# A change to a kernel

A Trainium2 kernel in raw Bass. Each change is traced through the code before it is run; then its result is given, and at the end why.

## The inputs

The reference program's inputs, by name, type and shape:

~~~text
x: float32 [6250, 128]
src: int32 [106250]
dst: int32 [106250]
edge_attr_128: float32 [106250, 128]
edge_weight: float32 [106250]
L0_gnn_W1: float32 [3, 128, 128]
L0_gnn_b1: float32 [3, 128]
L0_gnn_g1: float32 [3, 128]
L0_gnn_be1: float32 [3, 128]
L0_gnn_W2: float32 [3, 128, 128]
L0_gnn_b2: float32 [3, 128]
L0_gnn_gbn: float32 [2, 128]
L0_gnn_bbn: float32 [2, 128]
L1_gnn_W1: float32 [128, 128]
L1_gnn_b1: float32 [128]
L1_gnn_W2: float32 [128, 128]
L1_gnn_b2: float32 [128]
L2_gnn_W_l: float32 [128, 128]
L2_gnn_b_l: float32 [128]
L2_gnn_W_r: float32 [128, 128]
L2_gnn_gamma: float32 [128]
L2_gnn_beta: float32 [128]
L3_gnn_W_pool: float32 [128, 128]
L3_gnn_b_pool: float32 [128]
L3_gnn_W1_self: float32 [128, 128]
L3_gnn_W1_neigh: float32 [128, 128]
L3_gnn_b1: float32 [128]
L3_gnn_W2_self: float32 [128, 128]
L3_gnn_W2_neigh: float32 [128, 128]
L3_gnn_b2: float32 [128]
~~~

## The kernel

This version passes the check below. Parts that the changes do not touch are left out, as marked.

~~~python
import numpy as np
from contextlib import ExitStack
import concourse.bass as bass
from concourse import mybir
N = 6250
E = 106250
D = 128
GT = 8
G = 2 * -(-E // (2 * 128 * GT))
T = G * GT
EP = T * 128
GE = GT * 128
W = 128
NR = N + 150
BLK = 625
NBLK = N // BLK
TN = 125
TPB = BLK // TN
BIG = 3.0e38
CHUNK = -(-N // (G // 2))
# ... lines 21 to 23 left out
SUBJ = 5
# ... lines 25 to 27 left out
HALF = 375
TW = SUBJ * BLK
WIN = 5
NHI = N // TN
KEYS = WIN * NHI
NWIN = BLK // WIN
NSLICE = 2 * NBLK
SLICE_AT = (0, HALF)
SLICE_W = (HALF, BLK - HALF)
SLICE_TILES = (HALF // TN, TPB - HALF // TN)
# ... lines 38 to 49 stand in the diff
NWP = 2
DONE_AT = tuple(11 + 21 * (c // 2) + 11 * (c % 2) for c in range(NBLK - 1)) + (G,)
PART_AT = {DONE_AT[c] + 2 + d: c * NBLK + d for c in range(NBLK - 1) for d in range(NBLK)}
ZPARTS = 5
ZBUILT = 7
# ... lines 55 to 57 left out
HALO = 63
HL = T // 2
HWIDE = HL + 2 * HALO
# ... lines 61 to 64 left out
def build_program(nc, a, out):
    F32, I32, BF16, U8 = mybir.dt.float32, mybir.dt.int32, mybir.dt.bfloat16, mybir.dt.uint8
    ALU, ACT, AX = mybir.AluOpType, mybir.ActivationFunctionType, mybir.AxisListType
    ctx = ExitStack()
    with ctx:
        def sb(name, shape, dt=F32):
            return ctx.enter_context(nc.sbuf_tensor(name, shape, dt))
        def sem(name):
            return ctx.enter_context(nc.semaphore(name))
# ... lines 74 to 87 left out
        X, CX = sb_with("X", ([128, N],), "CX")
        PAN = sb("PAN", [128, 6400])
        at_b = -(-nc.sbuf_base // 32) * 32
        BB, CB = sb_with("BB", ([128, 6400],), "CB")
# ... lines 92 to 97 left out
        AA = sb("AA", [128, 6400])
# ... lines 99 to 107 left out
        XP2 = XP2F[:, :].bitcast(BF16)
# ... lines 109 to 128 stand in the diff
        ident = sb("ident", [128, 128])
        iota = sb("iota", [128, W])
        ones = sb("ones", [128, 128])
# ... lines 132 to 136 left out
        spare = sb("spare", [128, T])
        win_base = sb("win_base", [128, NBLK])
        win_n = sb("win_n", [128, NBLK])
        win_at = sb("win_at", [128, NBLK], I32)
        firsts = sb("firsts", [128, T], BF16)
# ... lines 142 to 158 left out
        weights = sb("weights", [128, len(wnames), 128])
        vnames = list(VECTORS)
        vectors = sb("vectors", [128, len(vnames)])
# ... lines 162 to 174 left out
        x_rows = BB[0:TN, :].rearrange("p (j f) -> p j f", f=D)
# ... lines 176 to 191 left out
        row_pen = DEG[0:G, 4688:4688 + GE]
# ... lines 193 to 207 stand in the diff
        share_at = spare[:, :].bitcast(I32)
        share = dst_f
        half_dst, half_src = (DEG[:, j * 2 * HWIDE:(j + 1) * 2 * HWIDE].bitcast(I32) for j in range(2))
        half_w, half_key, half_tmp = (BB[:, past + j * 2 * HWIDE:past + (j + 1) * 2 * HWIDE] for j in range(3))
        share_junk = half_tmp.bitcast(BF16)
# ... lines 213 to 215 left out
        lo_spare = spare[:, :]
        share_lo, share_hi = src_f[:, 0:T], ew[:, 0:T]
        left = [AA[:, b * 640:(b + 1) * 640].rearrange("p (j f) -> p j f", f=D) for b in range(2)]
        PS = ctx.enter_context(nc.psum_tensor("PS", [128, 4096], F32))
# ... lines 220 to 227 left out
        slice_ps = [PS[:, 512 * h:512 * h + SLICE_W[h]] for h in range(2)]
        turn_ps = [PS[:, 1024 * (m + 1):1024 * (m + 2)].bitcast(BF16).rearrange("p (b x) -> p b x", b=2)[:, :, 0:640]
# ... lines 230 to 236 stand in the diff
        msg_ps = PS[:, 1024:2048]
        node_ps = PS[:, 512:1024]
# ... lines 239 to 243 left out
        loaded = sem("loaded")
        dve_chain = sem("dve_chain")
        const_ready = sem("const_ready")
# ... lines 247 to 255 left out
        pen_out = sem("pen_out")
# ... lines 257 to 267 stand in the diff
        slice_full = sem("slice_full")
        slice_kept = sem("slice_kept")
        slice_lin = sem("slice_lin")
        slice_done = sem("slice_done")
        counts_out = [sem(f"counts_out{h}") for h in range(2)]
        stage_clear = sem("stage_clear")
        place_chain = sem("place_chain")
        split_chain = sem("split_chain")
        xp_ready = sem("xp_ready")
# ... lines 277 to 290 left out
        blank_built = sem("blank_built")
        blanked = {c: sem(f"blanked{c}") for c in range(ZBUILT, NBLK)}
        shares_blank = sem("shares_blank")
        halves_in = sem("halves_in")
# ... lines 295 to 306 left out
        rows_split = sem("rows_split")
# ... lines 308 to 360 left out
        ss_ready = sem("ss_ready")
        ss_kept = sem("ss_kept")
        rows_full = sem("rows_full")
# ... lines 364 to 377 left out
        tick = sb("tick", [128, 4])
# ... lines 379 to 383 left out
        def bc(col, n):
            return col.to_broadcast([128, n])
# ... lines 386 to 388 left out
        def pool_gather(pool, source):
            for g in range(G):
                if g > 1:
                    pool.wait_ge(rows_weighed, g - 1)
                for k in range(GT):
                    t = g * GT + k
                    nc.gpsimd.indirect_dma_start(
                        out=gbuf[g % 2][:, k, :], out_offset=None, in_=source,
                        in_offset=bass.IndirectOffsetOnAxis(ap=src_i[:, t:t + 1], axis=0),
# ... lines 398 to 403 stand in the diff
            done = sum(on_dve(w) for w in range(v + 1))
# ... lines 405 to 445 left out
        def sp_cast_panels(sp, n):
            for u in range(NBLK * NSUB):
# ... lines 448 to 455 left out
                c, s = divmod(u, NSUB)
                sp.dma_start(panel[v % NPAN], (turned if n == 3 else counts)[c:c + 1, :, s * TW:(s + 1) * TW].rearrange(
# ... lines 458 to 463 stand in the diff
            i -= h * SLICE_PAIRS[0]
            first = NWIN * c + h * SLICE_WINS[0] + 2 * i
            return 2 * c + h, i, first, min(2, SLICE_WINS[h] - 2 * i)
# ... lines 467 to 478 left out
        def ring_free(pe, item):
# ... lines 480 to 483 left out
            else:
                pe.wait_ge(turn_taken, item - 1 - sum(k <= item - 2 for k in lin_items))
# ... lines 486 to 498 stand in the diff
                ring_free(pe, lin_item(k))
                pe.wait_ge(slice_kept, k + 1)
                nc.tensor.matmul(turn_lin_ps[lin_item(k) % 2][:, 0:SLICE_W[h]], wt["L0_W1_0"], A[:, lo:lo + SLICE_W[h]],
                                 start=True, stop=True).then_inc(slice_done, 1)
            def slice_product(k):
                c, h = divmod(k, 2)
# ... lines 505 to 513 stand in the diff
                        nc.tensor.matmul(slice_ps[h], xpart[part][0:TN, j, :], tile[h][0:TN, j, :],
                                         start=(j == 0 and part == 0), stop=False)
                    for q in range(j * SLICE_TILES[h], (j + 1) * SLICE_TILES[h]):
                        t, hi = divmod(q, NHI)
# ... lines 518 to 526 left out
                for t in range(SLICE_TILES[h]):
                    for part in range(3):
                        last = nc.tensor.matmul(slice_ps[h][:, t * TN:(t + 1) * TN],
                                                xpart[part][0:TN, c * TPB + SLICE_AT[h] // TN + t, :],
# ... lines 531 to 544 stand in the diff
                slice_product(k)
            linear(NSLICE - 1)
            pe.wait_ge(slice_lin, NSLICE)
# ... lines 548 to 633 left out
        def act_dense(act, n):
# ... lines 635 to 651 left out
            act.sem_inc(lin_src, NBLK)
            if n == 1:
                blank_slices(act, ZEROS_AT["taken1"])
        def act_split_rows(act, m):
            def block(c):
                act.wait_ge(rows_full, NBLK * m + c + 1)
                if c > 1:
# ... lines 659 to 664 stand in the diff
            for c in range(NBLK):
# ... lines 666 to 670 left out
        def act_build(act):
# ... lines 672 to 698 left out
            def take_turn(k, r):
# ... lines 700 to 705 left out
                to = stage[at % 2][0:TN, m * TURN_HI * TN:(m + 1) * TURN_HI * TN]
                nc.scalar.activation(to.rearrange("p (b k n) -> p b k n", b=2, n=TN),
                                     turn_ps[turn_item(k, r) % 2][0:TN, :, :, 0:TN], ACT.Copy,
# ... lines 709 to 715 stand in the diff
                if k:
# ... lines 717 to 729 left out
            linear(NSLICE - 1)
            act.wait_ge(slice_lin, NSLICE)
# ... lines 732 to 743 stand in the diff
            for dst, src in ((half_dst, a["dst_half"]), (half_src, a["src_half"]), (half_w, a["ew_half"])):
                sp.dma_start(dst, src).then_inc(halves_in, 16)
            for at in range(NBLK * TPB):
                sp.wait_ge(turn_taken, TURNS * (at + 1))
# ... lines 748 to 769 stand in the diff
                pool.wait_ge(pair_kept, pairs_before(k + 1))
# ... lines 771 to 777 stand in the diff
            pool.wait_ge(shares_blank, need)
            pool.value_load(zneed_i[0:1, G - 1:G], min_val=1, max_val=NBLK)
            begun = 0
            for half in range(2):
                if half:
                    for b in range(3):
                        pool.wait_ge(shares_out[b], 16 * ((begun - b + 2) // 3))
                    pool.wait_ge(shares_blank, NBLK)
# ... lines 786 to 797 left out
        def placed_after(dve, ins):
            places[0] += 1
            ins.then_inc(place_chain, 1)
            dve.wait_ge(place_chain, places[0])
        def divided(dve, tmp, of, by, shift):
            tmp_i = tmp[2].bitcast(I32)
            placed_after(dve, nc.vector.tensor_scalar(tmp_i, of, 1.0 / by, shift, ALU.mult, ALU.subtract))
            placed_after(dve, nc.vector.tensor_copy(tmp[0], tmp_i))
            placed_after(dve, nc.vector.scalar_tensor_tensor(out=tmp[1], in0=tmp[0], scalar=-float(by), in1=of,
                                                     op0=ALU.mult, op1=ALU.add))
            placed_after(dve, nc.vector.scalar_tensor_tensor(out=tmp[0], in0=tmp[1], scalar=float(by), in1=tmp[0],
                                                     op0=ALU.is_ge, op1=ALU.add))
            placed_after(dve, nc.vector.scalar_tensor_tensor(out=tmp[1], in0=tmp[0], scalar=-float(by), in1=of,
                                                     op0=ALU.mult, op1=ALU.add))
        def dve_half_weights(dve, h, part):
            def step(n, ins):
                ins.then_inc(half_chain, 1)
                dve.wait_ge(half_chain, 7 * h + n)
            here = slice(h * HWIDE, (h + 1) * HWIDE)
            rest, but_last = slice(h * HWIDE + 1, (h + 1) * HWIDE), slice(h * HWIDE, (h + 1) * HWIDE - 1)
            end = slice((h + 1) * HWIDE - 1, (h + 1) * HWIDE)
            same_as, before_it, behind_it = (half_tmp[:, 0:HWIDE], half_tmp[:, HWIDE:2 * HWIDE],
                                             half_key[:, HWIDE:2 * HWIDE])
            if part == 0:
                nc.vector.memset(same_as[:, 0:1], 0.0)
                step(1, nc.vector.tensor_tensor(out=same_as[:, 1:HWIDE], in0=half_dst[:, rest], in1=half_dst[:, but_last],
                                                op=ALU.is_equal))
            elif part == 1:
                nc.vector.tensor_tensor_scan(before_it, same_as, half_w[:, here], zero_c[:, :], ALU.mult, ALU.add)
            elif part == 2:
                nc.vector.tensor_tensor_scan(behind_it[:, HWIDE - 2::-1], same_as[:, HWIDE - 1:0:-1],
                                             half_w[:, but_last][:, ::-1], half_w[:, end], ALU.mult, ALU.add)
                step(2, nc.vector.tensor_copy(behind_it[:, HWIDE - 1:HWIDE], half_w[:, end]))
                nc.vector.tensor_copy(same_as[:, 0:1], half_dst[:, h * HWIDE:h * HWIDE + 1])
            elif part == 3:
                step(3, nc.vector.tensor_tensor(out=before_it, in0=before_it, in1=behind_it, op=ALU.add))
            elif part == 4:
                nc.vector.tensor_scalar(half_key[:, here], half_dst[:, here], same_as[:, 0:1], KEYW, ALU.subtract, ALU.mult)
                step(4, nc.vector.tensor_tensor(out=before_it, in0=before_it, in1=half_w[:, here], op=ALU.subtract))
            elif part == 5:
                nc.vector.tensor_tensor(out=half_key[:, here], in0=half_key[:, here], in1=half_src[:, here], op=ALU.add)
                step(5, nc.vector.tensor_scalar(before_it, before_it, NORM_EPS, None, ALU.max))
            elif part == 6:
                step(6, nc.vector.reciprocal(before_it, before_it))
            else:
                step(7, nc.vector.tensor_tensor(out=half_w[:, here], in0=half_w[:, here], in1=before_it, op=ALU.mult))
# ... lines 844 to 850 stand in the diff
            inner = lambda of: of.rearrange("p (h e) -> p h e", h=2)[:, :, HALO:HALO + HL]
            wide = lambda of: of.rearrange("p (h e) -> p h e", h=2)
# ... lines 853 to 875 left out
        def dve_split_rows(dve, r):
            dve_casts(dve, r + 1, 0, (0, 1, 2))
            for c in range(NBLK):
                dve.wait_ge(rows_staged, NBLK * r + c + 3)
                rows, at = ST[c % 2][0:TN, :, :], slice(c * TPB, (c + 1) * TPB)
                split_high(dve, rows, at).then_inc(split_chain, 1)
                dve.wait_ge(split_chain, 2 * NBLK + NBLK * r + c + 1)
# ... lines 883 to 946 stand in the diff
                dve.wait_ge(slice_lin, 2 * c + 2)
                for h, (lo, w) in enumerate(((0, 313), (313, 312))):
                    nc.vector.bn_stats(stats[:, 2 * c + h, :], A[:, c * BLK + lo:c * BLK + lo + w]).then_inc(stats_done, 1)
# ... lines 950 to 1069 left out
        def pe_chunk_linear(pe, lin, c, w, src, ps, own=None):
# ... lines 1071 to 1707 left out
        def act_affine(act, m, src, dst=None, ss=None):
# ... lines 1709 to 1769 left out
        def dve_rownorm(dve, k, r, term, after, twice=False, by_length=False, pieces=None):
            def add(i, b):
# ... lines 1772 to 1778 left out
                else:
                    ins = nc.vector.tensor_tensor(out=SS[b][:, :], in0=X[:, cols(i, b)],
# ... lines 1781 to 1877 left out
        def dve_times(dve, dst, other, op, tell, after=None):
# ... lines 1879 to 1891 left out
        def link(dve, ins):
            chained[0] += 1
            ins.then_inc(dve_chain, 1)
            dve.wait_ge(dve_chain, chained[0])
# ... lines 1896 to 1914 left out
        def dve_general(dve, n, keys, index, scale=None, extra=None, extra_cols=None, maximum=False,
                        start=None):
# ... lines 1917 to 1957 left out
        def _(sp):
# ... lines 1959 to 1966 stand in the diff
            sp.wait_ge(source_zero, 1)
            sp.dma_start(table[N:NR, :].rearrange("(p r) f -> p (r f)", p=75), SSB[0:75, 0:2 * D]).then_inc(pen_out, 16)
            def usual(sp):
# ... lines 1970 to 1975 stand in the diff
                    sp.wait_ge(counts_out[h], 16 * NBLK)
                for n in range(1, 5):
                    sp_cast_panels(sp, n)
# ... lines 1979 to 1986 stand in the diff
# ... lines 1987 to 1990 left out
        def _(pool):
            nc.gpsimd.memset(ident[:, :], 1.0).then_inc(const_ready, 1)
            nc.gpsimd.iota(iota[:, :], pattern=[[1, W]], base=0, channel_multiplier=0,
# ... lines 1994 to 2013 stand in the diff
# ... lines 2014 to 2017 left out
            with pool.If(flag[pool] == 0):
                pool_shares(pool)
                pool.wait_ge(xp_ready, NBLK)
            with pool.Else():
                pool_general(pool, 3, table)
# ... lines 2023 to 2028 stand in the diff
            with pool.Else():
# ... lines 2030 to 2032 left out
# ... lines 2033 to 2038 stand in the diff
            def two_linears(m, first, src):
                if first:
# ... lines 2041 to 2046 stand in the diff
# ... lines 2047 to 2090 left out
        def _(dve):
# ... lines 2092 to 2104 left out
            nc.vector.memset(keyloc[:, :], -1.0)
# ... lines 2106 to 2112 stand in the diff
                                              axis=AX.X, op=ALU.min))
            link(dve, nc.vector.tensor_reduce(out=most, in_=dst_f[:, :].rearrange("p (g k) -> p g k", k=GT),
                                              axis=AX.X, op=ALU.max))
            dve.sem_inc(lohi_done, 1)
# ... lines 2117 to 2167 left out
            link(dve, nc.vector.tensor_tensor(
                out=keyloc[:, 0:T].rearrange("p (g k) -> p g k", k=GT),
                in0=dst_f[:, :].rearrange("p (g k) -> p g k", k=GT),
# ... lines 2171 to 2176 stand in the diff
                dve.sem_inc(lin_src, NBLK)
# ... lines 2178 to 2330 left out
        rows = np.zeros((128, N // TN, D), x.dtype)
# ... lines 2332 to 2345 left out
    x, dst = np.asarray(inputs["x"]), np.asarray(inputs["dst"])
# ... lines 2347 to 2378 left out
~~~

## The check

Each version is built for the chip and then run in the instruction-level simulator with its race detector on. The run must end, and the outputs must be finite and agree with the reference within bounds. A version can fail by a data race, a semaphore race, a deadlock, NaN or inf, wrong values, a read of memory that it has not written, or a refusal by the build. The simulator fills memory that was never written with NaN and refuses most reads of bytes that still belong to an earlier tile.

## Change 1, to the kernel above

~~~diff
--- before.py
+++ after.py
@@ -38,12 +38,15 @@
 SLICE_WINS = (HALF // WIN, NWIN - HALF // WIN)
 SLICE_PAIRS = tuple(-(-w // 2) for w in SLICE_WINS)
 PAIRS = sum(SLICE_PAIRS)
-RING = 4
+QUAD = 4
+RING = 2
+SLICE_QUADS = tuple(-(-p // 2) for p in SLICE_PAIRS)
 TURN_HI = 10
 TURNS = NHI // TURN_HI
 LIN_AT = 3
 PAIR_STEPS = 46
-OHW = 384
+KEYS_AT = 47
+KEYS_ROUNDS = ((0,),) + tuple(tuple(range(q, min(q + 2, NBLK))) for q in range(1, NBLK, 2))
 KEYW = 8192.0
 SPARE_GAP = 32
 KRW = GE + 256
@@ -109,20 +112,25 @@
         xpart = [HH[:, 0:3200].bitcast(BF16).rearrange("p (j f) -> p j f", f=D),
                  HH[:, 3200:6400].bitcast(BF16).rearrange("p (j f) -> p j f", f=D),
                  XP2.rearrange("p (j f) -> p j f", f=D)]
+        input_rows = AA[0:TN, :].rearrange("p (j f) -> p j f", f=D)
         halves = [w[:, :].rearrange("p (j f) -> p j f", f=D) for w in (XH, XL)]
         at_hot = -(-nc.sbuf_base // 32) * 32 + 3200
         SSB = sb("SSB", [128, 2 * BLK])
         SS = [SSB[:, b * BLK:(b + 1) * BLK] for b in range(2)]
         ST = [sb(f"ST{b}", [128, TPB, D]) for b in range(2)]
-        hot = nc.alloc_sbuf_tensor_at("hot", [128, 2 * RING * OHW], BF16, offset=at_hot)
-        hot_lo = [hot[:, r * OHW:r * OHW + 128] for r in range(2 * RING)]
-        hot_key = [hot[:, r * OHW + 128:r * OHW + 128 + KEYS] for r in range(2 * RING)]
+        hot_size = QUAD * (128 + 2 * TN)
+        hot = nc.alloc_sbuf_tensor_at("hot", [128, RING * hot_size], BF16, offset=at_hot)
+        hot_lo = [hot[:, r * hot_size:r * hot_size + QUAD * 128].rearrange("p (n w) -> p n w", w=QUAD) for r in range(RING)]
+        hot_key = [hot[:, r * hot_size + QUAD * 128:(r + 1) * hot_size].rearrange("p (a n w) -> p a n w", a=2, w=QUAD)
+                   for r in range(RING)]
         src_i = sb("src_i", [128, T + 2 * GT], I32)
         dst_f = sb("dst_f", [128, T])
+        at_slots = -(-nc.sbuf_base // 32) * 32
         src_f = sb("src_f", [128, T + 2 * GT])
+        ew = sb("ew", [128, T + GT])
+        slot_key = nc.alloc_sbuf_tensor_at("slot_key", [128, 2 * NBLK * NWIN + 2 * QUAD], BF16, offset=at_slots)
         flag_i = sb("flag_i", [1, 1], I32)
         keyloc = sb("keyloc", [128, T + GT])
-        ew = sb("ew", [128, T + GT])
         is_end = sb("is_end", [128, T], BF16)
         idx_slot = [sb(f"idx_slot{b}", [128, GT], I32) for b in range(2)]
         col_slot = [sb(f"col_slot{b}", [128, GT]) for b in range(2)]
@@ -193,15 +201,12 @@
         in_sums = DEG[0:TN, 5728:5728 + TURNS * NBLK * TPB].rearrange("p (c j) -> p c j", c=TURNS)
         stage_of = DEG[:, 2176:5312]
         stage = [DEG[:, :].bitcast(U8)[:, 4 * (2176 + 1568 * u):4 * (2176 + 1568 * u) + N] for u in range(2)]
-        last_i = X[:, 5120:5120 + T].bitcast(I32)
-        pairs_i = X[:, 0:NBLK * 512].bitcast(I32).rearrange("p (q e) -> p q e", q=NBLK)
-        win_tmp = [PAN[:, j * NBLK * 128:(j + 1) * NBLK * 128].rearrange("p (q e) -> p q e", q=NBLK) for j in range(5)]
-        win_tmp.append(BB[:, 0:NBLK * 128].rearrange("p (q e) -> p q e", q=NBLK))
-        win_junk = [of[:, j * T // 2:(j + 1) * T // 2].bitcast(BF16) for of in (BB, PAN) for j in range(NBLK // 2)]
-        wide_iota = BB[:, 2200:2200 + KEYS]
-        iota_h = firsts[:, 0:KEYS]
-        slot_lo = src_f[:, :].bitcast(BF16)[:, 0:NBLK * NWIN]
-        slot_key = ew[:, :].bitcast(BF16)[:, 0:NBLK * NWIN]
+        last_i = spare[:, :].bitcast(I32)
+        pairs_of = [BB[:, 1664:2176], AA[:, 3072:4096], AA[:, 4096:5120]]
+        win_of = [BB[:, 2176:2176 + 5 * 128], AA[:, 5120:5120 + 5 * 256]]
+        win_junk = [BB[:, 4064 + j * T // 2:4064 + (j + 1) * T // 2].bitcast(BF16) for j in range(4)]
+        iota_h = firsts[:, 0:128 * QUAD].rearrange("p (n w) -> p n w", w=QUAD)
+        slot_lo = src_i[:, :].bitcast(BF16)
         near_w, near_k, same, before, behind = (BB[0:G, j * KRW:(j + 1) * KRW] for j in range(5))
         near_i = near_k.bitcast(I32)
         unit_w = SSB[0:G, 0:GE]
@@ -230,7 +235,7 @@
                    .rearrange("p b (k n) -> p b k n", n=128) for m in range(2)]
         turn_lin_ps = [PS[:, 1024 * (m + 1):1024 * (m + 1) + HALF] for m in range(2)]
         pair_ps = [PS[:, 3072 + 512 * m:3584 + 512 * m].rearrange("p (w e) -> p w e", w=2)[:, :, 0:KEYS] for m in range(2)]
-        slots_ps = PS[:, 1024:1024 + 2 * NBLK * 128].rearrange("p (m q n) -> p m q n", m=2, q=NBLK)[:, :, :, 0:TN]
+        slots_ps = [PS[:, 512 * m:512 * (m + 1)].rearrange("p (m q n) -> p m q n", m=2, q=2)[:, :, :, 0:TN] for m in range(2)]
         unit_ps = [PS[:, 2048 + 512 * h:2048 + 512 * h + 4 * G].rearrange("p (k g) -> p k g", k=4) for h in range(2)]
         agg_ps = [PS[:, 512 * b:512 * b + W] for b in range(2)]
         extra_ps = [PS[:, 1024 + 512 * b:1024 + 512 * b + W] for b in range(2)]
@@ -257,11 +262,13 @@
         source_zero = sem("source_zero")
         tiles_in = sem("tiles_in")
         win_ready = sem("win_ready")
-        wins_in = sem("wins_in")
+        wins_in = [sem(f"wins_in{b}") for b in range(3)]
         wins_read = sem("wins_read")
         keys_ready = sem("keys_ready")
+        spare_made = sem("spare_made")
         keys_full = sem("keys_full")
         keys_kept = sem("keys_kept")
+        sources_in = sem("sources_in")
         hot_full = sem("hot_full")
         pair_made = sem("pair_made")
         pair_kept = sem("pair_kept")
@@ -398,6 +405,50 @@
                     ).then_inc(gathered[g % 2], 16)
         def piece(of, c):
             return of[bass.ds(c, 1), 0:128 * CROW].rearrange("a (p f) -> (a p) f", p=128)
+        def window_buffer(r):
+            return 0 if r == 0 else 1 + (r - 1) % 2
+        def window_loads(r):
+            return sum(len(KEYS_ROUNDS[q]) for q in range(r + 1) if window_buffer(q) == window_buffer(r))
+        def window_pairs(r):
+            of = pairs_of[window_buffer(r)]
+            return of.rearrange("p (q e) -> p q e", e=512)[:, 0:len(KEYS_ROUNDS[r]), :]
+        def window_tmp(r):
+            count = 1 if r == 0 else 2
+            return [win_of[min(r, 1)][:, j * count * 128:(j + 1) * count * 128].rearrange("p (q e) -> p q e", q=count)[
+                :, 0:len(KEYS_ROUNDS[r]), :] for j in range(5)]
+        def pool_window_pairs(r):
+            for x, q in enumerate(KEYS_ROUNDS[r]):
+                nc.gpsimd.indirect_dma_start(
+                    out=window_pairs(r)[:, x, :].bitcast(I32), out_offset=None, in_=a["edge_pairs"],
+                    in_offset=bass.IndirectOffsetOnAxis(ap=win_at[:, q:q + 1], axis=0)).then_inc(wins_in[window_buffer(r)], 16)
+        def first_cast(c):
+            return max(1, 2 * c)
+        def second_cast(c):
+            return min(2 * c + 3, 2 * NBLK)
+        def act_split_input(act):
+            def cast(to, c):
+                nc.scalar.activation(to[0:TN, c * TPB:(c + 1) * TPB, :], input_rows[:, c * TPB:(c + 1) * TPB, :], ACT.Copy
+                                     ).then_inc(split_chain, 1)
+            act.wait_ge(loaded, 16 * 3)
+            for c in range(NBLK + 1):
+                if c < NBLK:
+                    cast(xpart[0], c)
+                if c:
+                    act.wait_ge(rows_split, c)
+                    cast(xpart[1], c - 1)
+        def pool_split_input(pool):
+            pool.wait_ge(loaded, 16 * 3)
+            for c in range(NBLK + 1):
+                if c < NBLK:
+                    at = slice(c * TPB, (c + 1) * TPB)
+                    pool.wait_ge(split_chain, first_cast(c))
+                    nc.gpsimd.tensor_tensor(out=input_rows[:, at, :], in0=input_rows[:, at, :], in1=xpart[0][0:TN, at, :],
+                                            op=ALU.subtract).then_inc(rows_split, 1)
+                if c:
+                    at = slice((c - 1) * TPB, c * TPB)
+                    pool.wait_ge(split_chain, second_cast(c - 1))
+                    nc.gpsimd.tensor_tensor(out=xpart[2][0:TN, at, :], in0=input_rows[:, at, :], in1=xpart[1][0:TN, at, :],
+                                            op=ALU.subtract).then_inc(xp_ready, 1)
         def on_dve(v):
             return v % NSUB in ON_DVE[1 + v // (NBLK * NSUB)]
         def cast_done(v):
@@ -458,6 +509,13 @@
                     "a p f -> (a p) f")).then_inc(panel_in[v % NPAN], 16)
         def pairs_before(k):
             return PAIRS * (k // 2) + (SLICE_PAIRS[0] if k % 2 else 0)
+        def quads_before(k):
+            return sum(SLICE_QUADS) * (k // 2) + (SLICE_QUADS[0] if k % 2 else 0)
+        def quad_pairs(u):
+            c, i = divmod(u, sum(SLICE_QUADS))
+            if i < SLICE_QUADS[0]:
+                return PAIRS * c + 2 * (i + 1)
+            return PAIRS * c + SLICE_PAIRS[0] + min(2 * (i - SLICE_QUADS[0] + 1), SLICE_PAIRS[1])
         def pair_windows(n):
             c, i = divmod(n, PAIRS)
             h = int(i >= SLICE_PAIRS[0])
@@ -486,13 +544,24 @@
         def pe_first_dense(pe):
             def pair(n):
                 k, i, first, count = pair_windows(n)
-                pe.wait_ge(hot_full, n + 1)
+                u = quads_before(k) + i // 2
+                pe.wait_ge(hot_full, u + 1)
                 if n > 1:
                     pe.wait_ge(pair_kept, n - 1)
                 for x in range(count):
-                    r = 2 * (n % RING) + x
-                    last = nc.tensor.matmul(pair_ps[n % 2][:, x, :], hot_lo[r], hot_key[r], start=True, stop=True)
+                    keys = hot_key[u % RING][:, i % 2, :, :].rearrange("p n (w a) -> p w a n", w=2)[:, x, :, :]
+                    last = nc.tensor.matmul(pair_ps[n % 2][:, x, :], hot_lo[u % RING][:, :, 2 * (i % 2) + x], keys,
+                                            start=True, stop=True)
                 last.then_inc(pair_made, 1)
+            def turn_keys(r):
+                pe.wait_ge(keys_ready, r + 1)
+                if r > 1:
+                    pe.wait_ge(slice_kept, r - 1)
+                for m, of in enumerate((window_tmp(r)[4], window_tmp(r)[1])):
+                    for x in range(len(KEYS_ROUNDS[r])):
+                        at = 512 * (r % 2) + (2 * m + x) * 128
+                        last = nc.tensor.transpose(PS[:, at:at + 128], of[:, x, :], ident[:, :])
+                last.then_inc(keys_full, 1)
             def linear(k):
                 c, h = divmod(k, 2)
                 lo = c * BLK + SLICE_AT[h]
@@ -505,9 +574,13 @@
                 pe.wait_ge(pair_kept, pairs_before(k + 1))
                 if k > 1:
                     pe.wait_ge(slice_kept, k - 1)
+                if k < len(KEYS_ROUNDS):
+                    pe.wait_ge(keys_kept, k + 1)
                 for j in range(NHI):
                     for n in pairs_at(k + 1, j):
                         pair(n)
+                    if j == KEYS_AT and k + 1 < len(KEYS_ROUNDS):
+                        turn_keys(k + 1)
                     if k == 0 and j % TPB == 0:
                         pe.wait_ge(xp_ready, j // TPB + 1)
                     for part in range(3):
@@ -531,14 +604,8 @@
                                                 ident_h[0:TN, 0:TN], start=False,
                                                 stop=(part == 2 and t == SLICE_TILES[h] - 1))
                 last.then_inc(slice_full, 1)
-            pe.wait_ge(keys_ready, 1)
-            for m, of in enumerate((win_tmp[4], win_tmp[1])):
-                for q in range(NBLK):
-                    last = nc.tensor.transpose(PS[:, 1024 + (m * NBLK + q) * 128:1024 + (m * NBLK + q + 1) * 128],
-                                               of[:, q, :], ident[:, :])
-            last.then_inc(keys_full, 1)
-            pe.wait_ge(keys_kept, 1)
-            pe.wait_ge(loaded, 16 * 4)
+            turn_keys(0)
+            pe.wait_ge(loaded, 16 * 3)
             for n in range(SLICE_PAIRS[0]):
                 pair(n)
             for k in range(NSLICE):
@@ -659,6 +726,8 @@
                     act.wait_ge(xp_ready, NBLK * (m + 1) + c - 1)
                 nc.scalar.activation(SS[c % 2][:, :], B[:, chunk_cols(c)], ACT.Relu, bias=cf[:, 4:5],
                                      scale=cf[:, 3:4]).then_inc(ss_ready, 1)
+            if m == 0:
+                act.wait_ge(blank_built, 16 * ZBUILT * 10)
             act.wait_ge(bn_coef, 2 * m + 2)
             block(0)
             block(1)
@@ -709,7 +778,7 @@
                                      accum_out=in_sums[:, m, at:at + 1]).then_inc(turn_taken, 1)
             act.wait_ge(source_zero, 1)
             act.wait_ge(stage_clear, 1)
-            act.wait_ge(loaded, 16 * 4)
+            act.wait_ge(loaded, 16 * 3)
             for n in range(SLICE_PAIRS[0]):
                 keep_pair(n)
             for k in range(NSLICE):
@@ -732,12 +801,8 @@
             for done in (lin_taken, lin_full, lin_src, dense_full, dense_taken):
                 act.sem_inc(done, NBLK)
             act.sem_inc(panel_used, NBLK * NSUB)
-            for h in range(2):
-                act.wait_ge(counts_out[h], 16 * NBLK)
         def act_build_rest(act):
-            act.wait_ge(blank_built, 16 * ZBUILT * 10)
             act.wait_ge(blank_out, 16)
-            act.sem_inc(shares_blank, ZBUILT)
         def sp_build(sp):
             sp.dma_start(blank.rearrange("p (m f) -> p m f", m=8),
                          SSB[:, 0:800].unsqueeze(1).to_broadcast([128, 8, 800])).then_inc(blank_out, 16)
@@ -748,22 +813,14 @@
                 sp.dma_start(turned[:, :, at * BLK:(at + 1) * BLK].rearrange("s p f -> p s f"),
                              stage[at % 2].rearrange("p (s f) -> p s f", s=NBLK)).then_inc(turned_out[at % 2], 16)
         def pool_build(pool):
-            x_rows = AA[0:TN, :].rearrange("p (j f) -> p j f", f=D)
             pool.wait_ge(pen_out, 32)
             nc.gpsimd.memset(stage_of, 0.0).then_inc(stage_clear, 1)
-            pool.wait_ge(loaded, 16 * 4)
-            for c in range(NBLK):
-                at = slice(c * TPB, (c + 1) * TPB)
-                rows = x_rows[:, at, :]
-                nc.gpsimd.tensor_copy(xpart[0][0:TN, at, :], rows).then_inc(split_chain, 1)
-                pool.wait_ge(split_chain, 2 * c + 1)
-                nc.gpsimd.tensor_tensor(out=rows, in0=rows, in1=xpart[0][0:TN, at, :], op=ALU.subtract
-                                        ).then_inc(rows_split, 1)
-                pool.wait_ge(rows_split, c + 1)
-                nc.gpsimd.tensor_copy(xpart[1][0:TN, at, :], rows).then_inc(split_chain, 1)
-                pool.wait_ge(split_chain, 2 * c + 2)
-                nc.gpsimd.tensor_tensor(out=xpart[2][0:TN, at, :], in0=rows, in1=xpart[1][0:TN, at, :], op=ALU.subtract
-                                        ).then_inc(xp_ready, 1)
+            pool.wait_ge(xp_ready, NBLK)
+            pool_window_pairs(1)
+            pool.wait_ge(win_ready, 2)
+            pool_window_pairs(2)
+            nc.gpsimd.iota(lo_spare, pattern=[[128 * SPARE_GAP, T]], base=0, channel_multiplier=SPARE_GAP,
+                           allow_small_or_imprecise_dtypes=True).then_inc(spare_made, 1)
             for k in range(NSLICE):
                 c, h = divmod(k, 2)
                 lo, w = ((0, HALF), (SUBJ * HALF, BLK - HALF))[h]
@@ -771,7 +828,12 @@
                 nc.gpsimd.dma_start(
                     counts[c:c + 1, :, :].rearrange("a p (s e) -> (a p) s e", s=NSUB)[:, :, lo:lo + SUBJ * w],
                     tile_of[h][:, :].rearrange("p (s e) -> p s e", s=NSUB)).then_inc(counts_out[h], 16)
+                if k + 3 < len(KEYS_ROUNDS):
+                    pool.wait_ge(keys_ready, k + 2)
+                    pool_window_pairs(k + 3)
         def pool_shares(pool):
+            pool.wait_ge(blank_built, 16 * ZBUILT * 10)
+            pool.sem_inc(shares_blank, ZBUILT)
             pool.wait_ge(share_ready, 1)
             need = pool.value_load(zneed_i[0:1, G // 2 - 1:G // 2], min_val=1, max_val=NBLK)
             pool.wait_ge(xp_ready, NBLK)
@@ -844,7 +906,7 @@
         def dve_share_column(dve, t):
             lo = (t // HL) * HWIDE + t % HL
             return nc.vector.scalar_tensor_tensor(
-                out=share_junk[:, (t % GT) * 128:(t % GT) * 128 + 2 * HALO + 1], in0=half_key[:, lo:lo + 2 * HALO + 1],
+                out=share_junk[:, (t % 16) * 128:(t % 16) * 128 + 2 * HALO + 1], in0=half_key[:, lo:lo + 2 * HALO + 1],
                 scalar=half_key[:, lo + HALO:lo + HALO + 1], in1=half_w[:, lo:lo + 2 * HALO + 1],
                 op0=ALU.is_equal, op1=ALU.mult, accum_out=share[:, t:t + 1])
         def dve_share_places(dve):
@@ -883,64 +945,110 @@
                 split_low(dve, rows, at)
                 if 2 <= c < NSUB - 1:
                     dve_casts(dve, r + 1, 0, (c + 1,))
-        def dve_windows(dve):
-            dve.wait_ge(tiles_in, 16)
-            for q in range(NBLK):
-                last = nc.vector.scalar_tensor_tensor(out=win_junk[q], in0=last_i, scalar=win_base[:, q:q + 1],
-                                                      in1=bc(ones[:, 0:1], T), op0=ALU.is_lt, op1=ALU.mult,
-                                                      accum_out=win_n[:, q:q + 1])
-            link(dve, last)
-            link(dve, nc.vector.tensor_scalar(win_at[:, :], win_n[:, :], float(T - 1), None, ALU.min))
+        def dve_windows(dve, q):
+            nc.vector.scalar_tensor_tensor(out=win_junk[q % 4], in0=last_i, scalar=win_base[:, q:q + 1],
+                                           in1=bc(ones[:, 0:1], T), op0=ALU.is_lt, op1=ALU.mult,
+                                           accum_out=win_n[:, q:q + 1])
+        def dve_windows_end(dve, first, end):
+            link(dve, nc.vector.tensor_scalar(win_at[:, first:end], win_n[:, first:end], float(T - 1), None, ALU.min))
             dve.sem_inc(win_ready, 1)
-        def dve_window_keys(dve):
-            dst_a, dst_b, src_a, src_b = (pairs_i[:, :, j * 128:(j + 1) * 128] for j in range(4))
-            base = win_base[:, :].unsqueeze(2).to_broadcast([128, NBLK, 128])
-            rel, local, src = win_tmp[0], win_tmp[1], win_tmp[2]
-            dve.wait_ge(wins_in, 16 * NBLK)
-            nc.vector.tensor_tensor(out=rel, in0=dst_a, in1=base, op=ALU.subtract)
-            nc.vector.tensor_tensor(out=src, in0=src_b, in1=src_a, op=ALU.subtract)
-            placed_after(dve, nc.vector.tensor_tensor(out=local, in0=dst_b, in1=dst_a, op=ALU.subtract))
-            nc.vector.scalar_tensor_tensor(out=local, in0=rel, scalar=0.0, in1=local, op0=ALU.is_lt, op1=ALU.mult)
-            placed_after(dve, nc.vector.scalar_tensor_tensor(out=src, in0=rel, scalar=0.0, in1=src,
-                                                             op0=ALU.is_lt, op1=ALU.mult))
-            nc.vector.tensor_tensor(out=local, in0=local, in1=rel, op=ALU.add)
-            placed_after(dve, nc.vector.tensor_tensor(out=src, in0=src, in1=src_a, op=ALU.add))
-            divided(dve, [win_tmp[3], win_tmp[4], win_tmp[5]], src, TN, 0.496)
-            placed_after(dve, nc.vector.scalar_tensor_tensor(out=local, in0=local, scalar=float(NHI), in1=win_tmp[3],
-                                                             op0=ALU.mult, op1=ALU.add))
-            dve.sem_inc(keys_ready, 1)
-            dve.wait_ge(keys_full, 1)
-            nc.vector.tensor_copy(slot_lo.rearrange("p (q n) -> p q n", q=NBLK), slots_ps[:, 0, :, :])
-            placed_after(dve, nc.vector.tensor_copy(slot_key.rearrange("p (q n) -> p q n", q=NBLK), slots_ps[:, 1, :, :]))
+        def dve_window_keys(dve, r, part):
+            first, count = KEYS_ROUNDS[r][0], len(KEYS_ROUNDS[r])
+            edges = window_pairs(r).bitcast(I32)
+            dst_a, dst_b, src_a, src_b = (edges[:, :, j * 128:(j + 1) * 128] for j in range(4))
+            base = win_base[:, first:first + count].unsqueeze(2).to_broadcast([128, count, 128])
+            rel, local, src, hi, lo = window_tmp(r)
+            whole_i = rel.bitcast(I32)
+            if part == 0:
+                dve.wait_ge(wins_in[window_buffer(r)], 16 * window_loads(r))
+                nc.vector.tensor_tensor(out=rel, in0=dst_a, in1=base, op=ALU.subtract)
+            elif part == 1:
+                nc.vector.tensor_tensor(out=src, in0=src_b, in1=src_a, op=ALU.subtract)
+            elif part == 2:
+                placed_after(dve, nc.vector.tensor_tensor(out=local, in0=dst_b, in1=dst_a, op=ALU.subtract))
+            elif part == 3:
+                nc.vector.scalar_tensor_tensor(out=local, in0=rel, scalar=0.0, in1=local, op0=ALU.is_lt, op1=ALU.mult)
+            elif part == 4:
+                placed_after(dve, nc.vector.scalar_tensor_tensor(out=src, in0=rel, scalar=0.0, in1=src,
+                                                                 op0=ALU.is_lt, op1=ALU.mult))
+            elif part == 5:
+                nc.vector.tensor_tensor(out=local, in0=local, in1=rel, op=ALU.add)
+            elif part == 6:
+                placed_after(dve, nc.vector.tensor_tensor(out=src, in0=src, in1=src_a, op=ALU.add))
+            elif part == 7:
+                placed_after(dve, nc.vector.tensor_scalar(whole_i, src, 1.0 / TN, 0.496, ALU.mult, ALU.subtract))
+            elif part == 8:
+                placed_after(dve, nc.vector.tensor_copy(hi, whole_i))
+            elif part == 9:
+                placed_after(dve, nc.vector.scalar_tensor_tensor(out=lo, in0=hi, scalar=-float(TN), in1=src,
+                                                                 op0=ALU.mult, op1=ALU.add))
+            elif part == 10:
+                placed_after(dve, nc.vector.scalar_tensor_tensor(out=hi, in0=lo, scalar=float(TN), in1=hi,
+                                                                 op0=ALU.is_ge, op1=ALU.add))
+            elif part == 11:
+                nc.vector.scalar_tensor_tensor(out=lo, in0=hi, scalar=-float(TN), in1=src, op0=ALU.mult, op1=ALU.add)
+            else:
+                placed_after(dve, nc.vector.scalar_tensor_tensor(out=local, in0=local, scalar=float(NHI), in1=hi,
+                                                                 op0=ALU.mult, op1=ALU.add))
+                dve.sem_inc(keys_ready, 1)
+        def dve_keep_keys(dve, r):
+            dve.wait_ge(keys_full, r + 1)
+            first, count = KEYS_ROUNDS[r][0], len(KEYS_ROUNDS[r])
+            at = slice(first * NWIN, (first + count) * NWIN)
+            los, keys = (slots_ps[r % 2][:, m, 0:count, :] for m in range(2))
+            nc.vector.tensor_copy(slot_lo[:, at].rearrange("p (q n) -> p q n", q=count), los)
+            both = slot_key[:, 2 * first * NWIN:2 * (first + count) * NWIN].rearrange("p (q n a) -> p q n a", q=count, a=2)
+            nc.vector.tensor_copy(both[:, :, :, 0], keys)
+            placed_after(dve, nc.vector.tensor_scalar(both[:, :, :, 1], keys, float(TN), None, ALU.subtract))
             dve.sem_inc(keys_kept, 1)
         def dve_build(dve):
             placed_after(dve, nc.vector.tensor_copy(ident_h[:, :], ident[:, :]))
-            placed_after(dve, nc.vector.tensor_copy(iota_h, wide_iota))
+            placed_after(dve, nc.vector.tensor_copy(iota_h, iota[:, :].unsqueeze(2).to_broadcast([128, 128, QUAD])))
             nc.vector.memset(ident_r[:, 0:1].bitcast(F32), 0.0)
             nc.vector.memset(ident_r[:, TN + 1:128].bitcast(F32), 0.0)
             placed_after(dve, nc.vector.tensor_copy(ident_r[0:TN, 1:TN + 1], ident[0:TN, 0:TN]))
-            dve_window_keys(dve)
-            shares_made = [0]
-            for n in range(NBLK * PAIRS):
-                k, i, first, count = pair_windows(n)
-                if n >= RING:
-                    dve.wait_ge(pair_made, n - RING + 1)
-                for x in range(count):
-                    w, r = first + x, 2 * (n % RING) + x
-                    nc.vector.tensor_scalar(hot_lo[r], iota_h[:, 0:128], slot_lo[:, w:w + 1], None, ALU.is_equal)
-                    last = nc.vector.tensor_scalar(hot_key[r], iota_h, slot_key[:, w:w + 1], None, ALU.is_equal)
-                last.then_inc(hot_full, 1)
-                late = n - PAIRS
-                if 0 <= late < 16:
-                    if late == 0:
-                        dve.wait_ge(halves_in, 16 * 3)
-                    dve_half_weights(dve, late // 8, late % 8)
-                elif late >= 16:
-                    for _ in range(2 if late % 5 < 3 else 1):
-                        if shares_made[0] < T:
-                            dve_share_column(dve, shares_made[0])
-                            shares_made[0] += 1
+            for part in range(13):
+                dve_window_keys(dve, 0, part)
+            dve_keep_keys(dve, 0)
+            def quad(k, i):
+                u = quads_before(k) + i
+                w = NWIN * (k // 2) + (SLICE_WINS[0] if k % 2 else 0) + QUAD * i
+                if u >= RING:
+                    dve.wait_ge(pair_made, quad_pairs(u - RING))
+                r = u % RING
+                nc.vector.tensor_tensor(out=hot_lo[r], in0=iota_h,
+                                        in1=slot_lo[:, w:w + QUAD].unsqueeze(1).to_broadcast([128, 128, QUAD]),
+                                        op=ALU.is_equal)
+                keys = slot_key[:, 2 * w:2 * w + 2 * QUAD].rearrange("p (a w) -> p a w", a=2)
+                nc.vector.tensor_tensor(out=hot_key[r],
+                                        in0=iota_h[:, 0:TN, :].unsqueeze(1).to_broadcast([128, 2, TN, QUAD]),
+                                        in1=keys.unsqueeze(2).to_broadcast([128, 2, TN, QUAD]),
+                                        op=ALU.is_equal).then_inc(hot_full, 1)
+            shares_made = 0
+            for k in range(NSLICE):
+                for i in range(SLICE_QUADS[k % 2]):
+                    quad(k, i)
+                    if 1 <= k < len(KEYS_ROUNDS) and i < 13:
+                        dve_window_keys(dve, k, i)
+                    if k == 1 and i < NBLK - 3:
+                        dve_windows(dve, i + 3)
+                    if k == 1 and i == NBLK - 3:
+                        dve_windows_end(dve, 3, NBLK)
+                    late = quads_before(k) + i - quads_before(2)
+                    if 0 <= late < 16:
+                        if late == 0:
+                            dve.wait_ge(halves_in, 16 * 3)
+                        dve_half_weights(dve, late // 8, late % 8)
+                    elif k > 2:
+                        for _ in range((5 if i % 5 else 3) if k % 2 else 2):
+                            if shares_made < T:
+                                column = dve_share_column(dve, shares_made)
+                                shares_made += 1
+                if 1 <= k <= len(KEYS_ROUNDS) - 1:
+                    dve_keep_keys(dve, k)
             dve.wait_ge(pair_made, NBLK * PAIRS)
+            placed_after(dve, column)
+            dve.wait_ge(spare_made, 1)
             dve_share_places(dve)
             dve.sem_inc(share_ready, 1)
             for c in range(NBLK):
@@ -1959,8 +2067,7 @@
             sp.dma_start(last_i, a["dst_last"].to_broadcast([128, T])).then_inc(tiles_in, 16)
             for dst, src in ((dst_i, a["dst_t"]), (row_h, a["dst_rows"]), (next_i, a["dst_next_t"])):
                 sp.dma_start(dst, src).then_inc(loaded_first, 16)
-            for dst, src in ((AA[:, :], a["x_rows"]), (weights[:, :, :], a["weights"]), (vectors[:, :], a["vectors"]),
-                             (src_i[:, :], a["src_t"])):
+            for dst, src in ((AA[:, :], a["x_rows"]), (weights[:, :, :], a["weights"]), (vectors[:, :], a["vectors"])):
                 sp.dma_start(dst, src).then_inc(loaded, 16)
             load_flag(sp)
             sp.dma_start(start_penalty, row_pen).then_inc(pen_out, 16)
@@ -1970,6 +2077,8 @@
                 sp_build(sp)
                 for b in range(2):
                     sp.sem_inc(rows_out[b], 16 * (NBLK // 2) * 5)
+                sp.wait_ge(pair_made, NBLK * PAIRS)
+                sp.dma_start(src_i[:, :], a["src_t"]).then_inc(sources_in, 16)
                 for u in range(2):
                     sp.wait_ge(turned_out[u], 16 * NBLK * TPB // 2)
                 for h in range(2):
@@ -1979,8 +2088,8 @@
                 sp_pool_rows(sp)
                 sp_last(sp)
             def general(sp):
-                sp.wait_ge(wins_in, 16 * NBLK)
-                for dst, src in ((ew[:, :], a["ew_t"]), (X[:, :], a["x_t"])):
+                sp.wait_ge(wins_in[0], 16)
+                for dst, src in ((src_i[:, :], a["src_t"]), (ew[:, :], a["ew_t"]), (X[:, :], a["x_t"])):
                     sp.dma_start(dst, src).then_inc(loaded, 16)
                 for r in range(7):
                     sp_rows(sp, r, table)
@@ -1994,20 +2103,16 @@
                            allow_small_or_imprecise_dtypes=True).then_inc(const_ready, 1)
             nc.gpsimd.iota(win_base[:, :], pattern=[[BLK, NBLK]], base=0, channel_multiplier=WIN,
                            allow_small_or_imprecise_dtypes=True).then_inc(const_ready, 1)
-            nc.gpsimd.iota(wide_iota, pattern=[[1, KEYS]], base=0, channel_multiplier=0,
-                           allow_small_or_imprecise_dtypes=True).then_inc(const_ready, 1)
             nc.gpsimd.iota(limits[:, :], pattern=[[BLK, NBLK]], base=BLK, channel_multiplier=0,
                            allow_small_or_imprecise_dtypes=True).then_inc(const_ready, 1)
-            nc.gpsimd.iota(lo_spare, pattern=[[128 * SPARE_GAP, T]], base=0, channel_multiplier=SPARE_GAP,
-                           allow_small_or_imprecise_dtypes=True).then_inc(const_ready, 1)
+            nc.gpsimd.memset(slot_key[:, :], 0.0).then_inc(const_ready, 1)
+            nc.gpsimd.memset(slot_lo[:, 0:NBLK * NWIN + QUAD], 0.0).then_inc(const_ready, 1)
             pool.wait_ge(const_ready, 6)
             nc.gpsimd.affine_select(out=ident[:, :], in_=ident[:, :], compare_op=ALU.is_equal, fill=0.0, base=0,
                                     pattern=[[-1, 128]], channel_multiplier=1).then_inc(const_ready, 1)
             pool.wait_ge(win_ready, 1)
-            for q in range(NBLK):
-                nc.gpsimd.indirect_dma_start(
-                    out=pairs_i[:, q, :], out_offset=None, in_=a["edge_pairs"],
-                    in_offset=bass.IndirectOffsetOnAxis(ap=win_at[:, q:q + 1], axis=0)).then_inc(wins_in, 16)
+            pool_window_pairs(0)
+            pool_split_input(pool)
             load_flag(pool)
             either(pool, lambda: pool_build(pool), lambda: pool_general(pool, 0, a["x"]))
             with pool.If(flag[pool] != 0):
@@ -2023,6 +2128,7 @@
                 rows_written(pool, 4)
                 pool_general(pool, 4, table)
             with pool.If(flag[pool] == 0):
+                pool.wait_ge(sources_in, 16)
                 for b in range(2):
                     pool.wait_ge(pool_out[b], 16 * NBLK // 2)
                 pool_gather(pool, table)
@@ -2033,6 +2139,7 @@
                 pool_general(pool, 6, table)
         @block.scalar
         def _(act):
+            act_split_input(act)
             load_flag(act)
             with act.If(flag[act] == 0):
                 act_build(act)
@@ -2041,6 +2148,9 @@
                     act_linear(act, 2 * m, ACT.Identity, f"L0_b1_{m}", dst=src)
                 act_batchnorm(act, 2 * m)
                 act_affine(act, 2 * m, src, dst=A)
+                if m == 0 and not first:
+                    for h in range(2):
+                        act.wait_ge(counts_out[h], 16 * NBLK)
                 act_linear(act, 2 * m + 1, ACT.Identity, f"L0_b2_{m}", dst=B)
                 if not first:
                     act_casts(act, m + 1, 0, (0, 1))
@@ -2106,7 +2216,11 @@
             nc.vector.memset(is_end[:, :], 0.0)
             link(dve, nc.vector.memset(long_seg[:, :], 0.0))
             dve.wait_ge(const_ready, 7)
-            dve_windows(dve)
+            dve.wait_ge(tiles_in, 16)
+            for q in range(3):
+                dve_windows(dve, q)
+            link(dve, nc.vector.tensor_copy(tick[:, 3:4], tick[:, 2:3]))
+            dve_windows_end(dve, 0, 3)
             dve.wait_ge(loaded_first, 16 * 3)
             link(dve, nc.vector.tensor_copy(dst_f[:, :], dst_i))
             link(dve, nc.vector.tensor_reduce(out=least, in_=dst_f[:, :].rearrange("p (g k) -> p g k", k=GT),
@@ -2171,6 +2285,7 @@
                 in1=PS[:, 512:512 + G].unsqueeze(2).to_broadcast([128, G, GT]), op=ALU.subtract))
             link(dve, nc.vector.tensor_copy(base_f, PS[0:1, 512:512 + G]))
             def first_general():
+                dve.wait_ge(xp_ready, NBLK)
                 dve.wait_ge(loaded, 16 * 6)
                 dve.wait_ge(pen_out, 32)
                 dve_general(dve, 0, a["dst_flat"], src_i, extra=DEG, start=X)
~~~

### Trace

1. The diff, in order.
 - Constants: `QUAD=4`, `RING=2`, `SLICE_QUADS=(19,13)`, `KEYS_AT=47`, six `KEYS_ROUNDS`.
 - Buffers: `hot` is re-laid. `slot_key` aliases `src_f` and part of `ew`, `slot_lo` moves to `src_i`, `last_i` to `spare`, and window buffers go to BB and AA. `slots_ps` moves to banks 0 and 1.
 - Semaphores: `wins_in` becomes three; `spare_made` and `sources_in` are new.
 - Input split: shared between ACT and Pool, before the flag branch.
 - PE: `pair` reads quads, and `turn_keys` runs per round.
 - Waits on `blank_built` and `counts_out` move, as does the `shares_blank` increment.
 - DVE: windows, keys, quads and share columns are interleaved.
 - Loads: `src_t` is issued late, so `loaded` counts 3.

2. Sizes. T=832, slice windows are (75,50), pairs (38,25). `hot_size`=4*(128+250)=1512, and two slots take 6048 bytes against the old 8*384*2=6144. `slot_key` is 2508*2=5016 bytes over 3392+3360 bytes of `src_f` and `ew`. `slot_lo` needs 1254 of 1696 bf16. The last quad has w=1125+75+48=1248 and reads `slot_lo` to 1252 and `slot_key` to 2504. Both memsets cover this, so the overhanging windows are not unwritten.

3. Do the quad layouts agree? DVE compares `iota_h[n]` with `keys[a*4+w]`. `slot_key` stores (key, key-125) per window, so a=0 holds windows w and w+1. PE reads `hot_key[...][:, i % 2]` split as "(w a)", giving window x, half a, number n: 250 columns equal to key a*125+n. `hot_lo[..., 2*(i%2)+x]` is the same window. Keys past 249 give at least 125 in the second half, and rounding does not bring them back. The operands are bf16 with three free dims for `tensor_tensor` (the Trainium skill's DVE state page names three 3-D patterns for it). PE's stationary operand is stepped by 4 elements in SBUF, and the output is 250 columns of one bank.

4. Can the ring hang? quad(1,12) is u=31 and waits `quad_pairs(29)`=38+22=60. PE reaches `turn_keys(1)` at j=47. An even spread of 25 pairs over 50 steps gives about 62 by then; `pairs_at` is left out. Part 12 follows quad 12, `keys_ready` becomes 2, PE transposes, DVE keeps, and PE starts slice 1 on `keys_kept`>=2. For even slices part 12 comes at quad 12 of 19, which is earlier. The last round, 5, is turned in slice 4 and kept at DVE k=5, before PE slice 5 waits for 6. No cycle appears.

5. PSUM banks. `turn_keys(r)` writes bank r%2 while slice r-1 accumulates in the other. `pe.wait_ge(slice_kept, r - 1)` frees the slice r-2 data, and slice r waits `keys_kept`>=r+1 before its first start flag. The PSUM skill page says `first_mm` clears the bank's bits, so the transposes leave nothing behind. This closes for r=1, 2 and 5.

6. Window loads. Rounds 1, 3, 5 share buffer 1, with wait totals 32, 64, 80; rounds 2 and 4 share buffer 2. Pool issues round 3 after `keys_ready`>=2, round 4 after >=3, round 5 after >=4, so each buffer is consumed and its semaphore full first. Pool waits `win_ready`>=2 after issuing round 1. DVE reaches that increment at k=1, i=7, needing only round 1's data. ACT needs no count store before slice 2, so Pool's pause closes.

7. Does AA still hold rows? `pool.wait_ge(xp_ready, NBLK)` precedes round 1's DMA. The last `xp_ready` follows `second_cast`, so ACT's reads are over too. Windows stay in AA[3072:6400] until k=5. If A shared AA, which left-out lines decide, column 3072 would be reached only at slice 9.

8. Split counts. ACT's order is x0[0]=1, x0[1]=2, x1[0]=3, x0[2]=4, x1[1]=5 and finally x1[9]=20. `first_cast`=max(1,2c) and `second_cast`=min(2c+3,20) match for c=0, 1, 8, 9. Pool's subtract waits for ACT's read, and ACT's second cast waits `rows_split`. The split now overlaps the setup; whether a setup operand lives in HH or XP2 is in left-out lines.

9. `spare`: DMA writes `last_i`, DVE reads it until k=1, i=6, and link and `win_ready`=2 precede Pool's iota. DVE waits `spare_made` before its places. `src_i`: SP waits all 630 `pair_made`, which follow `hot_full` and DVE's reads; Pool waits `sources_in` before gathering. The `wins_in[0]` data in BB[1664:2176] and temps to 2816 stay below `win_junk` at 4064; `past` is left out.

10. DVE parts. Parts 0 and 1 are closed by part 2's wait, 3 by 4, 5 by 6, and 11 by 12. `rel` is reused as `whole_i` after part 6. Windows written at i=6 are followed by part 7's wait at i=7 before `win_n` is read. Keys kept at the end of k=1 overwrite windows 125 and 126, read by quad 12; part 12's wait lies between.

11. Share columns: odd slices 3..19 give 9*59=531 and even 4..18 give 8*19*2=304, total 835>=832. Three iterations hold at most 15 columns against 16 junk slots, ending at 2047 of 2168 bf16. `placed_after(dve, column)` is the next `place_chain` value, since no placed instruction follows round 5, so it is met by the right increment.

12. `shares_blank` is now raised by Pool, seven at once, while slices 7..9 are raised elsewhere. At most three can come from there, and Pool's own increment precedes its waits, so need<=7 or 10 means the same as before. ACT's SS rewrite waits `blank_built`, and its B write waits `counts_out`. In the general branch, waits for `loaded` 48 could be met by later loads; that matters only if the check's input takes that branch. `const_ready` is still six before the select.

13. Forecast. No printed line yields a certain fault. The riskiest new access is the window DMA into AA over the input rows, closed by `pool.wait_ge(xp_ready, NBLK)`. Remaining doubt lies with the early writes to HH and XP2 and the split increments of `shares_blank`. A pass is the likelier outcome.

Verdict before the run: it passes the check (chance of passing: 69 in 100).

### Result

The version passed the check. It also gave the right result on a Trainium2 chip.

## Why change 1 passed

A near version failed with a data race:

~~~text
RaceCondition: Single-core race (core 0)
WRITE(SSB) without proper synchronization with prior op READ(SSB) that updates blank_built to 1120, but this WRITE only waited on blank_built >= 0. The prior op is SDMA packets on HWDGE queue of Activation (qActDynamicHW) engines 0,1,2,3,4,5,6,7,8,9,10,11,12,13,14,15 (#69 on engine 0).
Prior Instruction I-9992 : ACT DMACopy out=[dt.float32@shares_set+25194624:[[32000, 128], [800, 4], [1, 800]]] in=[dt.float32@SSB_set:[[1250, 128], [0, 4], [1, 800]]] queue=qActDynamicHW mode=Copy oob_is_err=True cce_op=AluOpType.bypass single_packet=False ant_dge_precooked=True  update:S[blank_built]+=16
[cut]
~~~

From that version to this one:

~~~diff
--- before.py
+++ after.py
@@ -727,4 +727,6 @@
                 nc.scalar.activation(SS[c % 2][:, :], B[:, chunk_cols(c)], ACT.Relu, bias=cf[:, 4:5],
                                      scale=cf[:, 3:4]).then_inc(ss_ready, 1)
+            if m == 0:
+                act.wait_ge(blank_built, 16 * ZBUILT * 10)
             act.wait_ge(bn_coef, 2 * m + 2)
             block(0)
~~~

The easiest place to break was the SSB buffer. ACT's queue issues DMAs that read SSB as the source of the blank share blocks, and `act_split_rows` later rewrites SSB through `SS[c % 2]`.

The change takes `act.wait_ge(blank_built, 16 * ZBUILT * 10)` out of `act_build_rest`. The same wait goes to Pool in `pool_shares`, where it guards the blank blocks in DRAM but does not hold ACT. `act.wait_ge(blank_out, 16)` stays, but it covers only SP's own blank DMA.

What keeps ACT safe is the wait in `act_split_rows`, under `if m == 0:` and ahead of `block(0)`. It asks for 16*7*10 = 1120, exactly the value in the message.

The near version differs only by lacking these two lines. Its run reports a WRITE(SSB) that "only waited on blank_built >= 0", against the read by ACT DMACopy I-9992 on `qActDynamicHW`. The printed part of the message does not name the writing instruction; it is likely the Relu activation into SS.

The deciding rule is in the message and agrees with the DMA skill page: issuing a DMA from an engine's queue does not order its reads before that engine's later writes, and a wait for the full completion count does. Before the change, the wait in `act_build_rest` gave that protection.

The trace in hindsight. The forecast was right. Step 12 decided it: "ACT's SS rewrite waits `blank_built`" names the line whose absence fails in the near run. The step states it in half a sentence, without the count 1120 or the removed wait, and step 13 ranks another access as riskiest. 

Step 4 rested on an assumed even spread from the left-out `pairs_at`. Step 6's claim that ACT needs no count store before slice 2, and steps 7 to 9 in part, also lean on left-out lines. The pass settles, for the path that ran, the doubts over early writes to HH and XP2 and over the split increments of `shares_blank`. The general-branch doubt about `loaded` 48 stays open, since nothing printed shows that branch was run.

To carry over. When a wait on a DMA's completion moves from one engine to another, list every later write that the old wait protected on the first engine, including rewrites of the DMA's source buffer, and find a full-count wait ahead of each.
